# A change to a kernel

A Trainium2 kernel in raw Bass. Each change is traced through the code before it is run; then its result is given, and at the end why.

## The inputs

From the reference program:

~~~python
kernel_name = 'mk_gps_d2_gnn_r8_6f8a42'
~~~

The reference program's inputs, by name, type and shape:

~~~text
x: float32 [2500, 256]
src: int32 [80000]
dst: int32 [80000]
L0_gnn_W_l_f: float32 [128, 256]
L0_gnn_b_l_f: float32 [128]
L0_gnn_W_r_f: float32 [128, 256]
L0_gnn_W_l_b: float32 [128, 256]
L0_gnn_b_l_b: float32 [128]
L0_gnn_W_r_b: float32 [128, 256]
L0_gnn_gamma: float32 [256]
L0_gnn_beta: float32 [256]
L0_mix_Wqkv: float32 [768, 256]
L0_mix_bqkv: float32 [768]
L0_mix_Wproj: float32 [256, 256]
L0_mix_bproj: float32 [256]
L0_mix_temperature: float32 [1, 8, 1, 1]
L0_ffn_Wr: float32 [256, 8]
L0_ffn_W1s: float32 [256, 1024]
L0_ffn_b1s: float32 [1024]
L0_ffn_W2s: float32 [1024, 256]
L0_ffn_b2s: float32 [256]
L0_ffn_W1p: float32 [8, 256, 1024]
L0_ffn_b1p: float32 [8, 1024]
L0_ffn_W2p: float32 [8, 1024, 256]
L0_ffn_b2p: float32 [8, 256]
L1_gnn_gamma: float32 [256]
L1_gnn_beta: float32 [256]
L1_gnn_W_l: float32 [256, 256]
L1_gnn_b_l: float32 [256]
L1_gnn_W_r: float32 [256, 256]
L1_mix_w_qkv: float32 [1536, 256]
L1_mix_w_out: float32 [256, 512]
L1_mix_b_out: float32 [256]
L1_ffn_W_fx: float32 [256, 512]
L1_ffn_b_fx: float32 [512]
L1_ffn_W_x: float32 [256, 512]
L1_ffn_b_x: float32 [512]
L1_ffn_W_slice: float32 [64, 64]
L1_ffn_b_slice: float32 [64]
L1_ffn_W_q: float32 [64, 64]
L1_ffn_W_k: float32 [64, 64]
L1_ffn_W_v: float32 [64, 64]
L1_ffn_W_out: float32 [512, 256]
L1_ffn_b_out: float32 [256]
L1_ffn_temperature: float32 [1, 8, 1, 1]
~~~

## The kernel

This version passes the check below. Parts that the changes do not touch are left out, as marked.

~~~python
import concourse.bass as bass
from concourse import mybir
from contextlib import ExitStack
import numpy as np
class Steps:
    def __init__(self, eng, sem, base=0):
        self.eng, self.sem, self.base, self.n = eng, sem, base, 0
    def then(self, instruction):
        instruction.then_inc(self.sem, 1)
        self.n += 1
        self.eng.wait_ge(self.sem, self.base + self.n)
def graph_network(nc, a, out):
    fp32, bf16, fp16, i32 = mybir.dt.float32, mybir.dt.bfloat16, mybir.dt.float16, mybir.dt.int32
    ALU, ACT, AX = mybir.AluOpType, mybir.ActivationFunctionType, mybir.AxisListType
    ds = bass.ds
    N, C = a["x"].shape
    E = a["src"].shape[0]
    P = 128
    T = -(-N // P)
    NP = T * P
# ... lines 21 to 25 left out
    CH = E // P
# ... lines 27 to 32 left out
    def sb(stack, name, shape, dt=fp32):
        return stack.enter_context(nc.sbuf_tensor(name, shape, dt))
    live = []
    def sem(name):
        live.append(nc.alloc_semaphore(name))
        return live[-1]
# ... lines 39 to 44 left out
    with top:
# ... lines 46 to 49 left out
        identh = sb(top, "identh", [P, P], fp16)
# ... lines 51 to 58 left out
        A_dram = nc.dram_tensor("A_dram", [T, P, NP], fp16, kind="Internal").ap()
# ... lines 60 to 64 left out
        AT_dram = nc.dram_tensor("AT_dram", [T, P, T, P], fp16, kind="Internal").ap()
        def spread(ap, axis, n):
            shape = list(ap.shape)
            shape.insert(axis, n)
            return ap.unsqueeze(axis).broadcast_to(shape)
# ... lines 70 to 88 left out
        def norm_stage(tag, eps=1e-5, gamma=None, beta=None, counted=0, loads=(), router=None, zeroed=()):
# ... lines 90 to 103 left out
            with tmp, nc.Block() as block:
# ... lines 105 to 118 left out
                def _(dve):
# ... lines 120 to 151 left out
                    for b in range(NB):
# ... lines 153 to 155 left out
                        if gb is not None:
                            dve.wait_ge(s_gb, 32)
                            dve.wait_ge(s_norm, b * WT + WT)
                            dve.tensor_tensor(blk(XN, b), blk(XN, b), spread(gb[:, 0, :], 1, WT), ALU.mult).then_inc(s_affine, 1)
                            dve.wait_ge(s_affine, b * 2 + 1)
                            dve.tensor_tensor(blk(XN, b), blk(XN, b), spread(gb[:, 1, :], 1, WT), ALU.add).then_inc(s_affine, 1)
# ... lines 162 to 189 left out
                def _(pe):
                    def turn(t, h):
# ... lines 192 to 212 left out
                    for b in range(NB):
                        if b * CB >= NBANK:
                            pe.wait_ge(s_free, (b + 1) * CB - NBANK)
                        for k in range(WT):
# ... lines 217 to 221 left out
                            if b < NB - 1:
                                for h in range(CB):
                                    turn(t, h)
                        if b == NB - 1:
                            for h in range(CB):
                                for k in range(WT):
                                    turn(b * WT + k, h)
# ... lines 229 to 232 left out
        def graph_stage(keep):
            FQ, Q, SHIFT = 2, 2, 10
            WD = 32
            HD = WD // 2
            KW, HB, NW, XW, SB = WD * T, HD * T, NP // HD, P // WD, T // (P // WD)
            BLOCKS, HW, FETCH = NP // WD, NP // HD // 2, 4
            CHP = CH + FQ + Q
            ZH, ZN = 2 * P, T // 2
            FW, RT, CNT = 2 * P + 1, 2, 2 * P
            early = NB // 2
            SOON = ZN - 2 * early - 2
            ROOTS = 2 * early
            AHEAD = -(-(ZN - ROOTS) // 2)
            most = NW * (CH // Q + 1)
            BIAS = 1 << (Q * most).bit_length()
            assert most < 2 ** (31 - SHIFT) and CH < 1 << SHIFT and NW % FETCH == 0 and HW <= P
# ... lines 249 to 257 stand in the diff
            s_ats = [sem("at_stored0"), sem("at_stored1")]
            s_as = [sem("a_stored0"), sem("a_stored1")]
            s_x = [sem(f"x_loaded{b}") for b in range(NB)]
            s_wl, s_wr, s_bl, s_gp, s_pad = sem("wl_loaded"), sem("wr_loaded"), sem("linear_bias_loaded"), sem("constants"), sem("x_padded")
            s_wq, s_wn, s_gm, s_gr, s_ws = sem("wl_squared"), sem("wl_lengths"), sem("wl_longest"), sem("wl_root"), sem("wl_scaled")
            s_var, s_rt, s_norm = sem("x_variance"), sem("x_root"), sem("x_normed")
            s_xp, s_xt = sem("x_turned"), sem("x_turned_copied")
            s_z, s_zh, s_zr, s_zm = sem("z_product"), sem("z_high"), sem("z_raw"), sem("z_rest")
            s_rp, s_rc = sem("root_product"), sem("root_copied")
            s_fw, s_fc = sem("forward_summed"), sem("forward_copied")
            with tmp:
# ... lines 269 to 277 stand in the diff
                woff = sb(tmp, "window_offset", [P, BLOCKS + 1])
                mm = sb(tmp, "chunk_minmax", [GRP, 2, NG])
                wlo = sb(tmp, "window_low_i", [GRP, NW], i32)
                wlf = sb(tmp, "window_low", [GRP, 2, NW])
                cid = sb(tmp, "chunk_id_i", [GRP, NG], i32)
                cif = sb(tmp, "chunk_id", [GRP, 2, NG])
                hab = sb(tmp, "chunk_reach", [GRP, 2, NW, NG])
                val = sb(tmp, "chunk_value", [GRP, 2, NW, NG])
                rmx = sb(tmp, "range_max", [GRP, 2, NW])
                rcol = sb(tmp, "range_col", [HW, 4])
                rrow = sb(tmp, "range_row", [1, 6, NW + 1])
# ... lines 289 to 297 stand in the diff
                strip = [strips[:, k, :] for k in range(2)]
                low = strips[0:GRP, :, :].rearrange("p k n -> p (k n)").bitcast(i32).rearrange("p (j g e) -> p j g e", j=4, e=P)
                wl = sb(tmp, "wl", [P, CB, 2 * P])
                wr = sb(tmp, "wr", [P, CB, 2 * P])
                wsq = sb(tmp, "wl_squares", [P, CB, 2 * P])
                gz = sb(tmp, "z_scale", [P, 3])
                raw = [sb(tmp, f"z_raw{k}", [P, 2, 2 * P]) for k in range(2)]
                zb, AG, back, bl = keep
                def fetch(eng, w):
                    return eng.value_load(par[0:1, ds(w, 1)])
                def fetch_some(eng, w):
                    return list(nc.values_load_multi_w_load_instructions(par[0:1, w:w + FETCH], engines=[eng.engine])[1])
                def parts(eng, packed):
                    before = eng.compute_val((packed >> SHIFT) & (2 ** (31 - SHIFT) - 1))
                    offset = eng.compute_val((packed & (2 ** SHIFT - 1)) + BIAS - before * Q)
                    return nc.s_assert_within(before, 0, most, skip_runtime_bounds_check_because="it counts groups"), offset
                def load(eng, w):
                    return parts(eng, fetch(eng, w))
                def chunk(n, offset, q):
                    return nc.s_assert_within(n * Q + offset + (FQ + q - BIAS), 0, CHP - 1, skip_runtime_bounds_check_because=
                                              "a window ends at most FQ + Q chunks past its first, or Q - 1 past its last")
# ... lines 319 to 341 left out
                with nc.Block() as block:
# ... lines 343 to 366 left out
                    def _(pool):
                        pool.memset(X[:, T - 1, :], 0.0).then_inc(s_pad, 1)
                        pool.iota(iot[:, :], [[HD * T, 2], [1, T], [T, HD]], base=0, channel_multiplier=0).then_inc(s_io, 1)
# ... lines 370 to 372 left out
                        pool.iota(iow[:, :, :], [[1, P], [0, 2]], base=0, channel_multiplier=0, allow_small_or_imprecise_dtypes=True).then_inc(s_io, 1)
# ... lines 374 to 390 left out
                    def _(dve):
# ... lines 392 to 411 left out
                            dve.wait_ge(s_rt, n + 1)
                            st.then(dve.reciprocal(lnr[:, g], lnr[:, g]))
                            newton_rsqrt(dve, st, lnr[:, g], lnmv[:, 1, g], lnmv[:, 2, g])
                            if n:
                                dve.wait_ge(s_gp, 4)
                                st.then(dve.tensor_scalar(lnr[:, T - 1:T], lnr[:, T - 1:T], mask[:, 0:1], None, ALU.mult))
                        def normalise(tiles):
                            for t in tiles:
                                dve.tensor_scalar(XN[:, t, :], X[:, t, :], lnmv[:, 0, t:t + 1], lnr[:, t:t + 1],
                                                  ALU.subtract, ALU.mult).then_inc(s_norm, 1)
                        def range_step(instruction, tiles):
                            instruction.then_inc(s_ch, 1)
                            st.n += 1
# ... lines 425 to 431 stand in the diff
                        dve.tensor_copy(wlf[:, 0, :], wlo[:, :])
                        dve.tensor_scalar(wlf[:, 1, :], wlo[:, :], float(HD - 1), None, ALU.add)
                        dve.tensor_scalar(cif[:, 0, :], cid[:, :], -1.0, float(CH), ALU.mult, ALU.add)
                        dve.tensor_scalar(cif[:, 1, :], cid[:, :], 1.0, None, ALU.add)
                        stats(range(early))
                        moments(0, range(early))
                        dve.wait_ge(s_wn, 1)
                        st.then(dve.tensor_reduce(gz[:, 0:1], bank[6][:, 0:2 * P], AX.X, ALU.max))
                        dve.tensor_scalar(gz[:, 0:1], gz[:, 0:1], 1e-30, None, ALU.max).then_inc(s_gm, 1)
                        scales(0, range(early))
                        normalise(range(early * WT))
                        dve.wait_ge(s_gr, 1)
                        st.then(dve.tensor_scalar(back[:, :], gz[:, 1:2], 1.0 / HALF_SCALE, None, ALU.mult))
# ... lines 445 to 464 left out
                        dve.tensor_tensor(hab[:, 0, :, :], spread(wlf[:, 1, :], 2, NG), spread(mm[:, 0, :], 1, NW), ALU.is_ge)
                        st.then(dve.tensor_tensor(hab[:, 1, :, :], spread(wlf[:, 0, :], 2, NG), spread(mm[:, 1, :], 1, NW), ALU.is_le))
                        st.then(dve.tensor_tensor(hab[:, 0, :, :], hab[:, 0, :, :], hab[:, 1, :, :], ALU.mult))
                        dve.tensor_tensor(val[:, 0, :, :], hab[:, 0, :, :], spread(cif[:, 0, :], 1, NW), ALU.mult)
                        st.then(dve.tensor_tensor(val[:, 1, :, :], hab[:, 0, :, :], spread(cif[:, 1, :], 1, NW), ALU.mult))
# ... lines 470 to 473 left out
                        for n, z in enumerate((lowc, key)):
# ... lines 475 to 481 left out
                        range_step(dve.tensor_scalar(rrow[:, 2, 0:NW], rrow[:, 0, 0:NW], -1.0, float(CH), ALU.mult, ALU.add), rest.pop(0))
                        range_step(dve.tensor_scalar(rrow[:, 2, 0:NW], rrow[:, 2, 0:NW], float(CH - 1), None, ALU.min), rest.pop(0))
                        range_step(dve.scalar_tensor_tensor(out=rint[:, :], in0=rrow[:, 1, 0:NW], scalar=float(Q - 1 - FQ), in1=rrow[:, 2, 0:NW],
                                                            op0=ALU.add, op1=ALU.subtract), rest.pop(0))
                        range_step(dve.tensor_scalar(rint[:, :], rint[:, :], Q.bit_length() - 1, None, ALU.arith_shift_right), rest.pop(0))
                        dve.memset(rrow[:, 3, 0:1], 0.0)
                        dve.memset(rrow[:, 2, NW:NW + 1], 0.0)
                        dve.tensor_scalar(rrow[:, 3, 1:NW + 1], rint[:, :], 1.0, None, ALU.max)
                        range_step(dve.memset(rrow[:, 5, :], 1.0), rest.pop(0))
                        range_step(dve.tensor_tensor_scan(rrow[:, 4, :], rrow[:, 5, :], rrow[:, 3, :], 0.0, ALU.mult, ALU.add), rest.pop(0))
                        dve.tensor_copy(pari[:, 0, :], rrow[:, 2, :])
                        range_step(dve.tensor_copy(pari[:, 1, :], rrow[:, 4, :]), rest.pop(0))
                        range_step(dve.tensor_scalar(pari[:, 1, :], pari[:, 1, :], SHIFT, None, ALU.logical_shift_left), rest.pop(0))
                        dve.tensor_tensor(par[:, :], pari[:, 0, :], pari[:, 1, :], ALU.bitwise_or).then_inc(s_par, 1)
                        for tiles in rest:
                            normalise(tiles)
                        dve.wait_ge(s_par, 1)
                        dve.wait_ge(s_io, 5)
                        dve.sem_inc(s_low, 1)
# ... lines 501 to 522 stand in the diff
                            return following
                        windows_straight(dve, window)
                    @block.scalar
                    def _(act):
                        for d, x in enumerate("fb"):
                            act.dma_start(wl[:, :, d * P:(d + 1) * P], a[f"L0_gnn_W_l_{x}"].rearrange("(k p) o -> p k o", p=P)).then_inc(s_wl, 16)
                        for d, x in enumerate("fb"):
                            act.dma_start(wr[:, :, d * P:(d + 1) * P], a[f"L0_gnn_W_r_{x}"].rearrange("(k p) o -> p k o", p=P)).then_inc(s_wr, 16)
                            act.dma_start(bl[:, d * P:(d + 1) * P], rows(a[f"L0_gnn_b_l_{x}"])).then_inc(s_bl, 16)
                        act.wait_ge(s_wl, 32)
                        act.activation(wsq[:, :, :], wl[:, :, :], ACT.Square).then_inc(s_wq, 1)
                        def root(n, blocks):
                            g = slice(blocks[0] * WT, (blocks[-1] + 1) * WT)
                            act.wait_ge(s_var, n + 1)
# ... lines 537 to 566 left out
                        def shift(w, k):
                            act.activation(shifted[k][:, 0:CHP], lowc[:, :], ACT.Identity, bias=woff[:, ds(w, 1)]).then_inc(s_shift, 1)
                        def window(i, k, x, ranges, load_next):
                            before, _ = ranges
                            w = i * (2 * XW) + (k * XW + x)
                            following = load_next()
                            act.wait_ge(s_low, before + 1)
                            shift(w + 1, (x + 1) % 2)
                            begun = not isinstance(i, int) or i > 0
                            if begun or k or x:
                                copy(i, k, x - 1, before) if x else copy(i, k - 1, XW - 1, before) if k else copy(i - 1, 1, XW - 1, before)
                            if x == RT + 1 and isinstance(i, int) and ROOTS + i * 2 + k < ZN:
                                root_copy(ROOTS + i * 2 + k)
                            if x == 1 and begun:
                                forward_copy(i * 2 + (k - 2), k)
                            if not begun and k == 0 and x < SOON:
                                halves(ZN - SOON + x)
# ... lines 584 to 590 stand in the diff
                            act.activation(ats[k][:, :, x * WD:(x + 1) * WD].rearrange("p s (b d) -> p b s d", b=2),
                                           PS[:, 2 * (x % 2):2 * (x % 2) + 2, 0:HB].rearrange("p b (s d) -> p b s d", d=HD), ACT.Copy).then_inc(s_win, 1)
                            if not begun and not k:
                                return
                            copy_turned(t - 1, i - 1 if not k else i, 1 - k, x)
                        def copy_turned(t, i, k, x):
                            if x == 0 and not (isinstance(i, int) and i == 0):
                                act.wait_ge(s_as[k], i * 16)
                            act.wait_ge(s_tp, t * XW + (x + 1))
                            act.activation(strip[k][:, x * SB * P:(x + 1) * SB * P], bank[4 + x % 2][:, :].bitcast(fp16)[:, 0:SB * P], ACT.Copy).then_inc(s_ac, 1)
                        def forward_copy(t, k):
                            act.wait_ge(s_fw, t + 1)
                            act.activation(AG[:, ds(t, 1), :].rearrange("p t c -> p (t c)"), bank[6 + k][:, 0:FW], ACT.Copy).then_inc(s_fc, 1)
                        shift(0, 0)
                        halves(2 * early + 1)
                        turned(early + 2)
                        blocks_of_windows(act, window, AHEAD)
                        total = load(act, NW)[0]
                        copy(T // 2 - 1, 1, XW - 1, total)
                        for x in range(XW):
                            copy_turned(T - 1, T // 2 - 1, 1, x)
                        forward_copy(T - 2, 0)
# ... lines 613 to 620 stand in the diff
                        pe.wait_ge(s_gp, 4)
                        pe.wait_ge(s_wq, 1)
                        for c in range(CB):
                            last = pe.matmul(bank[6][:, 0:2 * P], onesf[:, :], wsq[:, c, :], start=c == 0, stop=c == CB - 1)
                        last.then_inc(s_wn, 1)
                        def turn_x(b):
                            if b:
                                pe.wait_ge(s_xt, CB * b)
                            for k in range(WT):
                                pe.wait_ge(s_norm, b * WT + k + 1)
                                for h in range(CB):
                                    last = pe.transpose(bank[6 + h][:, k * P:(k + 1) * P], XN[:, b * WT + k, h * P:(h + 1) * P], ident[:, :])
                            last.then_inc(s_xp, 1)
# ... lines 634 to 667 left out
                        pe.wait_ge(s_rng, 3)
                        for k in range(4):
                            pe.transpose(bank[5][0:1, k * HW:(k + 1) * HW], rcol[:, k:k + 1], ident[0:HW, 0:HW]).then_inc(s_tr, 1)
                        roots(ROOTS - 1)
                        pe.wait_ge(s_rc, ROOTS)
                        turn_x(early)
                        turn_x(early + 1)
                        product(2 * early)
                        product(2 * early + 1)
                        turn_x(early + 2)
                        pe.wait_ge(s_par, 1)
                        def window(i, k, x, h, ranges, load_next):
                            before, _ = ranges
# ... lines 681 to 698 stand in the diff
                            if block == 0 and h == 0:
                                soon(block)
                            with pe.Fori(before, following[0]) as n:
                                group(n)
                            if h == 0:
                                return following
                            if t >= 1:
                                turn(t - 1, 1 - k, x)
                                forward(t - 1, 1 - k, x)
                            if x == RT and ROOTS + t < ZN:
                                if t >= 2:
                                    pe.wait_ge(s_fc, t - 1)
                                roots(ROOTS + t)
# ... lines 712 to 718 left out
                        def turn(t, k, x):
# ... lines 720 to 723 left out
                            out3 = bank[4 + x % 2][:, :].bitcast(fp16).rearrange("p (s d) -> p s d", d=P)
# ... lines 725 to 736 left out
                        for x in range(XW):
                            turn(T - 1, 1, x)
                            forward(T - 1, 1, x)
        def backward_stage(keep, bn, loads):
# ... lines 741 to 756 left out
            with tmp:
                strips = [sb(tmp, f"back_strip{k}", [P, T, BT * P], fp16) for k in range(2)]
# ... lines 759 to 768 left out
                with nc.Block() as block:
# ... lines 770 to 784 left out
                    def _(pool):
                        for lo, hi in cuts:
                            pool.tensor_tensor(part(XN, 1, slice(lo, hi)), part(XN, 1, slice(lo, hi)), spread(bl[:, P:2 * P], 1, hi - lo), ALU.add).then_inc(s_bias, 1)
                    @block.tensor
                    def _(pe):
# ... lines 790 to 800 left out
                        def column_sums(src, d, g, final):
                            n = WT - final
                            last = pe.matmul(bank[6 + d][:, 0:n * P], onesf[:, :], src[:, g * WT:g * WT + n, :], start=g == 0, stop=False, skip_group_check=True)
                            if final:
                                last = pe.matmul(bank[6 + d][:, n * P:W], ones[:, :], src[:, T - 1, :], start=False, stop=True, skip_group_check=True)
                            return last
                        def back_columns(j):
# ... lines 808 to 810 left out
                            last = pe.matmul(bank[7][:, 0:n * P], onesf[:, :], part(XN, 1, slice(lo, lo + n)), start=j == 0, stop=False, skip_group_check=True)
                            if j == last_cut:
                                last = pe.matmul(bank[7][:, P:2 * P], ones[:, :], XN[:, T - 1, P:2 * P], start=False, stop=True, skip_group_check=True)
# ... lines 814 to 845 left out
                    def _(dve):
# ... lines 847 to 863 left out
                        def forward_h():
                            dve.tensor_tensor(part(XN, 0), part(XN, 0), spread(bl[:, 0:P], 1, T), ALU.add)
# ... lines 866 to 877 left out
                        def centre(d):
# ... lines 879 to 881 left out
                            for g in range(T // WT):
                                h = part(XN, d, four(g))
                                dve.tensor_tensor(h, h, spread(mean[:, d, :], 1, WT), ALU.subtract).then_inc(s_cen[d], 1)
# ... lines 885 to 907 left out
        def sage1_stage(sage, slices):
# ... lines 909 to 921 left out
            with tmp:
                zb = sb(tmp, "sg_z", [P, T, ZW], fp16)
                raw = [sb(tmp, f"sg_raw{k}", [P, C]) for k in range(2)]
                strips = [sb(tmp, f"sg_strip{k}", [P, T, P], fp16) for k in range(NBUF)]
# ... lines 926 to 931 left out
                with nc.Block() as block:
# ... lines 933 to 978 left out
                    def _(dve):
# ... lines 980 to 994 left out
                        def variance(n):
                            row_variance(dve, st, *CHAINS[n])
                            dve.sem_inc(s_var, 1)
# ... lines 998 to 1003 left out
                        for d in range(T):
                            last = strip(d)
                            if d == 1:
# ... lines 1007 to 1014 left out
                                for c in range(CB):
                                    last = dve.tensor_tensor(by_head(wf[:, c, :]), by_head(bank[c][:, :]), spread(tm[:, :], 2, G), ALU.mult)
                                st.then(last)
                            if d == 3:
                                dve.wait_ge(s_fold, IB + 1)
                                st.then(dve.tensor_tensor(by_head(bf[:, :]), by_head(bank[2][:, :]), spread(bsl[:, :], 1, I // G), ALU.add))
                                st.then(dve.tensor_tensor(by_head(bf[:, :]), by_head(bf[:, :]), spread(tm[:, :], 2, G), ALU.mult))
                                dve.sem_inc(s_pre, 1)
# ... lines 1023 to 1039 left out
                    def _(pe):
# ... lines 1041 to 1048 left out
                        def turn(first, end):
# ... lines 1050 to 1064 left out
                        for d in range(T):
# ... lines 1066 to 1080 left out
                            if d == 10:
                                pe.wait_ge(s_pre, 2)
                                turn(0, 4)
                                turn(4, 8)
                            if d == 18:
                                turn(8, 12)
                                turn(12, 16)
                        turn(16, 18)
# ... lines 1089 to 1129 left out
        def taylor_stage(weights, bn):
# ... lines 1131 to 1142 left out
            SB = [0, 1, 2, 3, 6, 7]
# ... lines 1144 to 1159 left out
            with tmp:
# ... lines 1161 to 1166 left out
                KK = [sb(tmp, f"ty_kk{k}", [P, G2, KVW]) for k in range(2)]
# ... lines 1168 to 1196 left out
                with nc.Block() as block:
                    @block.sync
                    def _(sp):
                        sp.wait_ge(s_io, 2)
                        for rows_dram, first in ((XS_dram, 0), (Y_dram, SURE)):
                            sp.dma_start(rows_dram[first * P:SLOTS * P, :].rearrange("(p t) (h c) -> p (t h) c", p=P, c=P),
                                         spread(zero[:, :], 1, (SLOTS - first) * CB)).then_inc(s_fill, 16)
# ... lines 1204 to 1221 left out
                    def _(pe):
# ... lines 1223 to 1232 left out
                        def turn(t):
# ... lines 1234 to 1242 left out
                        def moments(t):
                            k = t % 2
                            pe.wait_ge(s_k2, t + 1)
                            for g in range(G2):
                                flags = dict(start=False, stop=t == T - 1, skip_group_check=True)
                                if t == 0:
                                    pe.wait_ge(s_io, 2)
                                    pe.matmul(bank[6 + g][:, :], zero[:, :], wt[:, 0, 0:W], start=True, stop=False, skip_group_check=True)
# ... lines 1251 to 1255 left out
                        for t in range(T):
                            if t + 2 < T:
                                project(t + 2)
                            turn(t)
# ... lines 1260 to 1282 left out
                    def _(dve):
# ... lines 1284 to 1298 left out
                        def normalise(t):
# ... lines 1300 to 1316 left out
                            keys = KK[k][:, :, P:2 * P].rearrange("p g (h d) -> p g h d", d=D)
                            dve.tensor_tensor(keys, raw[k][:, C:2 * C].rearrange("p (g h d) -> p g h d", g=G2, d=D),
                                              spread(ss[k][:, 0, Hh:2 * Hh], 2, D).rearrange("p (g h) d -> p g h d", g=G2), ALU.mult).then_inc(s_kn, 1)
                            dve.tensor_tensor(by_head(QN[k][:, :]), by_head(raw[k][:, 0:C]), spread(ss[k][:, 0, 0:Hh], 2, D), ALU.mult).then_inc(s_kn, 1)
# ... lines 1321 to 1328 left out
                with nc.Block() as block:
                    @block.tensor
                    def _(pe):
# ... lines 1332 to 1339 left out
                        def sums(n):
                            t, g = n // G2, n % G2
                            for h in range(HG):
                                m = n * HG + h
                                pe.wait_ge(*made(m))
                                last = pe.matmul(bank[4 + g][h * D:(h + 1) * D, :], V[:, t, g, h * D:(h + 1) * D], FE[:, m % NF, :],
                                                 start=False, stop=False, skip_group_check=True)
                            last.then_inc(s_use, 1)
                        for g in range(G2):
                            pe.matmul(bank[4 + g][:, :], zero[:, :], wt[:, 0, 0:W], start=True, stop=False, skip_group_check=True)
# ... lines 1350 to 1361 left out
                        for g in range(G2):
                            pe.matmul(bank[4 + g][:, :], ndb[:, g, :], sel[:, :], start=False, stop=True, skip_group_check=True).then_inc(s_cor, 1)
# ... lines 1364 to 1423 left out
                with nc.Block() as block:
# ... lines 1425 to 1429 left out
                    def _(pool):
                        st = Steps(pool, s_bn)
                        for b in range(NB):
                            h, x = XN[:, b * WT:(b + 1) * WT, :], X[:, b * WT:(b + 1) * WT, :]
                            pool.tensor_tensor(x, x, spread(bp[:, :], 1, WT), ALU.add)
                            st.then(pool.tensor_tensor(h, h, spread(factor[:, :], 1, WT), ALU.mult))
                            st.then(pool.tensor_tensor(h, h, spread(vec_bn[:, 1, :], 1, WT), ALU.add))
# ... lines 1437 to 1439 left out
                    def _(pe):
# ... lines 1441 to 1448 left out
                        def products(s):
                            n, c = s // FC, s % FC
                            for h in range(HG):
                                m = s * HG + h
                                pe.wait_ge(*squared(p_fa, m))
                                last = pe.matmul(bank[4 + n % 2][h * D:(h + 1) * D, :], M[:, c, n % G2, h * D:(h + 1) * D], FE[:, m % NF, :],
                                                 start=False, stop=c == FC - 1, skip_group_check=True)
                            last.then_inc(p_use, 1)
                        def gram_and_linear(n):
# ... lines 1458 to 1463 left out
                            pe.matmul(bank[4 + n % 2][:, :], kvb[:, g, :], QT[:, g, cols_of(n)], start=True, stop=False, skip_group_check=True)
                        def diagonal(n):
                            pe.wait_ge(p_qq, n + 1)
                            pe.matmul(bank[4 + n % 2][:, :], dgb[:, n % G2, :], QQ[n % 2][:, :], start=False, stop=False, skip_group_check=True).then_inc(p_a, 1)
# ... lines 1468 to 1554 left out
        def experts_stage(held, arrived, la_weights):
# ... lines 1556 to 1582 left out
            with tmp:
# ... lines 1584 to 1602 left out
                def bounds(eng, e):
                    return (eng.value_load(tab[0:1, ds(e, 1)], min_val=0, max_val=SLOTS - 1),
                            eng.value_load(tab[0:1, ds(e + 1, 1)], min_val=1, max_val=SLOTS))
                with nc.Block() as block:
                    @block.sync
                    def _(sp):
# ... lines 1609 to 1611 left out
                        def store(e):
                            first, end = bounds(sp, e)
                            with sp.Fori(first, end) as t:
                                sp.wait_ge(s_rc, t + 2)
                                sp.dma_start(Y_dram[ds(t * P, P), :], XS[:, t, :]).then_inc(s_ys, 16)
# ... lines 1617 to 1631 left out
                        sp.sem_inc(s_yall, 1)
# ... lines 1633 to 1665 left out
                    def _(pe):
                        pe.wait_ge(s_c, 64)
                        pe.transpose(bank[7][:, 0:NX * FB], b1r[:, :], ident[0:NX * FB, 0:NX * FB]).then_inc(s_b, 1)
                        def shared(blocks, buf, arrived, routed_tiles=None):
                            with pe.Fori(*blocks) as b:
# ... lines 1671 to 1673 left out
                                for f in range(FB):
# ... lines 1675 to 1678 left out
                                    for c in range(CB):
                                        last = pe.matmul(bank[f % 6][:, :], w1[buf][:, c, f * P:(f + 1) * P], XT[:, c, ds(b * W, W)],
# ... lines 1681 to 1705 left out
                        pe.sem_inc(s_yf, WT)
                        pe.sem_inc(s_y, 1)
# ... lines 1708 to 1726 left out
                        pe.sem_inc(s_rg, 4)
                        pe.sem_inc(s_rc, 1)
                        pe.sem_inc(s_ry, 1)
# ... lines 1730 to 1745 left out
                    def _(act):
# ... lines 1747 to 1759 left out
                        def routed(e):
                            first, end = bounds(act, e)
                            with act.Fori(first, end) as t:
                                act.wait_ge(s_ry, t + 1)
                                for f in range(FB):
                                    act.wait_ge(s_rh, t * FB + (f + 1))
                                    act.activation(hid[:, f, 0:P], bank[f % 4][:, 0:P], ACT.Gelu, bias=b1[:, ds((e + 1) * FB + f, 1)]).then_inc(s_rg, 1)
# ... lines 1767 to 1784 left out
                    def _(dve):
# ... lines 1786 to 1793 left out
                        for k in range(K):
                            last = dve.tensor_tensor(sel[k][:, :, :], spread(iof[:, :], 1, T), spread(ixf[:, :, k], 2, NE), ALU.is_equal)
# ... lines 1796 to 1822 left out
                        st.then(dve.scalar_tensor_tensor(out=rank[:, :, :], in0=spread(ends[:, 2, 0:NE], 2, T), scalar=float(P), in1=rank[:, :, :],
# ... lines 1824 to 1832 left out
                        st.then(dve.tensor_tensor(X[:, :, :], X[:, :, :], spread(b2[:, 0, :], 1, T), ALU.add))
# ... lines 1834 to 1837 left out
                        with dve.Fori(0, NE) as e:
                            first, end = bounds(dve, e)
                            with dve.Fori(first, end) as t:
                                dve.wait_ge(s_ry, t + 2)
                                dve.tensor_tensor(XS[:, t, :], bank[4][:, 0:C], b2[:, ds(e + 1, 1), :].rearrange("p o c -> p (o c)"), ALU.add).then_inc(s_rc, 1)
# ... lines 1843 to 1853 left out
                        def variance(first, end):
                            row_variance(dve, st, first, end)
                            dve.sem_inc(s_var, 1)
# ... lines 1857 to 1859 left out
                        def normalise(t):
# ... lines 1861 to 1877 left out
                            keys = KK[k][:, :, P:2 * P].rearrange("p g (h d) -> p g h d", d=D)
                            dve.tensor_tensor(keys, raw[k][:, C:2 * C].rearrange("p (g h d) -> p g h d", g=G2, d=D),
                                              spread(ss[k][:, 0, Hh:2 * Hh], 2, D).rearrange("p (g h) d -> p g h d", g=G2), ALU.mult).then_inc(s_kn, 1)
                            dve.tensor_tensor(by_head(QN[k][:, :]), by_head(raw[k][:, 0:C]), spread(ss[k][:, 0, 0:Hh], 2, D), ALU.mult).then_inc(s_kn, 1)
# ... lines 1882 to 1889 left out
                with nc.Block() as block:
                    @block.tensor
                    def _(pe):
# ... lines 1893 to 1900 left out
                        def sums(n):
                            t, g = n // G2, n % G2
                            for h in range(HG):
                                m = n * HG + h
                                pe.wait_ge(*made(m))
                                last = pe.matmul(bank[4 + g][h * D:(h + 1) * D, :], V[:, t, g, h * D:(h + 1) * D], FE[:, m % NF, :],
                                                 start=False, stop=False, skip_group_check=True)
                            last.then_inc(s_use, 1)
                        for g in range(G2):
                            pe.matmul(bank[4 + g][:, :], zero[:, :], wt[:, 0, 0:W], start=True, stop=False, skip_group_check=True)
# ... lines 1911 to 1922 left out
                        for g in range(G2):
                            pe.matmul(bank[4 + g][:, :], ndb[:, g, :], sel[:, :], start=False, stop=True, skip_group_check=True).then_inc(s_cor, 1)
# ... lines 1925 to 1984 left out
                with nc.Block() as block:
# ... lines 1986 to 1990 left out
                    def _(pool):
                        st = Steps(pool, s_bn)
                        for b in range(NB):
                            h, x = XN[:, b * WT:(b + 1) * WT, :], X[:, b * WT:(b + 1) * WT, :]
                            pool.tensor_tensor(x, x, spread(bp[:, :], 1, WT), ALU.add)
                            st.then(pool.tensor_tensor(h, h, spread(factor[:, :], 1, WT), ALU.mult))
                            st.then(pool.tensor_tensor(h, h, spread(vec_bn[:, 1, :], 1, WT), ALU.add))
# ... lines 1998 to 2000 left out
                    def _(pe):
# ... lines 2002 to 2009 left out
                        def products(s):
                            n, c = s // FC, s % FC
                            for h in range(HG):
                                m = s * HG + h
                                pe.wait_ge(*squared(p_fa, m))
                                last = pe.matmul(bank[4 + n % 2][h * D:(h + 1) * D, :], M[:, c, n % G2, h * D:(h + 1) * D], FE[:, m % NF, :],
                                                 start=False, stop=c == FC - 1, skip_group_check=True)
                            last.then_inc(p_use, 1)
                        def gram_and_linear(n):
# ... lines 2019 to 2024 left out
                            pe.matmul(bank[4 + n % 2][:, :], kvb[:, g, :], QT[:, g, cols_of(n)], start=True, stop=False, skip_group_check=True)
                        def diagonal(n):
                            pe.wait_ge(p_qq, n + 1)
                            pe.matmul(bank[4 + n % 2][:, :], dgb[:, n % G2, :], QQ[n % 2][:, :], start=False, stop=False, skip_group_check=True).then_inc(p_a, 1)
# ... lines 2029 to 2115 left out
        def experts_stage(held, arrived, la_weights):
# ... lines 2117 to 2143 left out
            with tmp:
# ... lines 2145 to 2163 left out
                def bounds(eng, e):
                    return (eng.value_load(tab[0:1, ds(e, 1)], min_val=0, max_val=SLOTS - 1),
                            eng.value_load(tab[0:1, ds(e + 1, 1)], min_val=1, max_val=SLOTS))
                with nc.Block() as block:
                    @block.sync
                    def _(sp):
# ... lines 2170 to 2172 left out
                        def store(e):
                            first, end = bounds(sp, e)
                            with sp.Fori(first, end) as t:
                                sp.wait_ge(s_rc, t + 2)
                                sp.dma_start(Y_dram[ds(t * P, P), :], XS[:, t, :]).then_inc(s_ys, 16)
# ... lines 2178 to 2192 left out
                        sp.sem_inc(s_yall, 1)
# ... lines 2194 to 2226 left out
                    def _(pe):
                        pe.wait_ge(s_c, 64)
                        pe.transpose(bank[7][:, 0:NX * FB], b1r[:, :], ident[0:NX * FB, 0:NX * FB]).then_inc(s_b, 1)
                        def shared(blocks, buf, arrived, routed_tiles=None):
                            with pe.Fori(*blocks) as b:
# ... lines 2232 to 2234 left out
                                for f in range(FB):
# ... lines 2236 to 2239 left out
                                    for c in range(CB):
                                        last = pe.matmul(bank[f % 6][:, :], w1[buf][:, c, f * P:(f + 1) * P], XT[:, c, ds(b * W, W)],
# ... lines 2242 to 2266 left out
                        pe.sem_inc(s_yf, WT)
                        pe.sem_inc(s_y, 1)
# ... lines 2269 to 2287 left out
                        pe.sem_inc(s_rg, 4)
                        pe.sem_inc(s_rc, 1)
                        pe.sem_inc(s_ry, 1)
# ... lines 2291 to 2306 left out
                    def _(act):
# ... lines 2308 to 2320 left out
                        def routed(e):
                            first, end = bounds(act, e)
                            with act.Fori(first, end) as t:
                                act.wait_ge(s_ry, t + 1)
                                for f in range(FB):
                                    act.wait_ge(s_rh, t * FB + (f + 1))
                                    act.activation(hid[:, f, 0:P], bank[f % 4][:, 0:P], ACT.Gelu, bias=b1[:, ds((e + 1) * FB + f, 1)]).then_inc(s_rg, 1)
# ... lines 2328 to 2345 left out
                    def _(dve):
# ... lines 2347 to 2354 left out
                        for k in range(K):
                            last = dve.tensor_tensor(sel[k][:, :, :], spread(iof[:, :], 1, T), spread(ixf[:, :, k], 2, NE), ALU.is_equal)
# ... lines 2357 to 2383 left out
                        st.then(dve.scalar_tensor_tensor(out=rank[:, :, :], in0=spread(ends[:, 2, 0:NE], 2, T), scalar=float(P), in1=rank[:, :, :],
# ... lines 2385 to 2393 left out
                        st.then(dve.tensor_tensor(X[:, :, :], X[:, :, :], spread(b2[:, 0, :], 1, T), ALU.add))
# ... lines 2395 to 2398 left out
                        with dve.Fori(0, NE) as e:
                            first, end = bounds(dve, e)
                            with dve.Fori(first, end) as t:
                                dve.wait_ge(s_ry, t + 2)
                                dve.tensor_tensor(XS[:, t, :], bank[4][:, 0:C], b2[:, ds(e + 1, 1), :].rearrange("p o c -> p (o c)"), ALU.add).then_inc(s_rc, 1)
# ... lines 2404 to 2414 left out
                        def variance(first, end):
# ... lines 2416 to 2423 left out
                            dve.sem_inc(s_var, 1)
# ... lines 2425 to 2440 left out
                        for c in range(CB):
                            last = dve.tensor_tensor(by_la_head(la_wc[:, c, :]), by_la_head(la_wc[:, c, :]), spread(la_wm[:, c, :], 2, Dh), ALU.subtract)
# ... lines 2443 to 2478 left out
        def linear_attention_stage(weights, s_centred, sage):
# ... lines 2480 to 2494 left out
            with tmp:
# ... lines 2496 to 2510 left out
                with nc.Block() as block:
# ... lines 2512 to 2519 left out
                    def _(pe):
                        pe.wait_ge(s_centred, 1)
                        pe.wait_ge(s_z, 2)
                        pe.matmul(bank[4][:, :], zero[:, :], wc[:, 0, 0:W], start=True, stop=False, skip_group_check=True)
# ... lines 2524 to 2532 left out
                        def dots(t):
# ... lines 2534 to 2536 left out
                            for p in range(IB):
                                last = pe.matmul(bank[4][:, p * P:(p + 1) * P], V[k][:, p * P:(p + 1) * P], K[k][:, p * P:(p + 1) * P],
                                                 start=False, stop=t == T - 1, skip_group_check=True)
# ... lines 2540 to 2569 left out
                        def turn(b):
# ... lines 2571 to 2578 left out
                        for b in range(NB):
                            if b + 1 < NB:
                                project(b + 1)
                            turn(b)
# ... lines 2583 to 2616 left out
                    def _(dve):
                        st = Steps(dve, s_ch)
                        for t in range(T):
# ... lines 2620 to 2630 left out
                            dve.tensor_tensor(by_head(K[k][:, :]), by_head(bank[KV[t % DEEP][0]][:, :]), spread(ss[k][:, 2, 0:Hh], 2, Dh), ALU.mult).then_inc(s_k, 1)
# ... lines 2632 to 2664 left out
                        dve.sem_inc(s_var, 1)
# ... lines 2666 to 2676 left out
        def slice_stage(R, WTT, weights, folded):
            Hh, G = 8, a["L1_ffn_W_slice"].shape[1]
            D = a["L1_ffn_W_slice"].shape[0]
# ... lines 2680 to 2695 left out
            with tmp:
# ... lines 2697 to 2721 left out
                with nc.Block() as block:
# ... lines 2723 to 2846 left out
                    def _(dve):
                        st = Steps(dve, s_ch)
                        def before_exp(t):
# ... lines 2850 to 2854 left out
                            dve.tensor_tensor(by_head(lg[k][:, :]), by_head(lg[k][:, :]), spread(mx[k][:, 0, :], 2, G), ALU.subtract).then_inc(s_less, 1)
                        def after_exp(t):
# ... lines 2857 to 2860 left out
                            dve.tensor_tensor(by_head(pr[k][:, :]), by_head(pr[k][:, :]), spread(mx[k][:, 1, :], 2, G), ALU.mult).then_inc(s_p, 1)
                        row_variance(dve, st, *REST)
                        dve.sem_inc(s_var, 1)
# ... lines 2864 to 2897 left out
                        for q in range(2):
                            dve.tensor_tensor(at[half(q), :, :], own(bank[7], q), spread(am[half(q), 0, :], 2, G), ALU.subtract).then_inc(s_sm, 1)
# ... lines 2900 to 2907 left out
        with ExitStack() as attention:
# ... lines 2909 to 2912 left out
            with ExitStack() as part:
                keep = (sb(part, "z_halves", [P, T, 2, 2 * P + 2], fp16), sb(part, "forward_sums", [P, T, 2 * P + 1]), sb(part, "z_scale_back", [P, 1]), sb(part, "linear_bias", [P, 2 * P]))
# ... lines 2915 to 2960 left out
        with linear:
            part = linear
            D, G = a["L1_ffn_W_slice"].shape
# ... lines 2964 to 3016 left out
~~~

## The check

Each version is built for the chip and then run in the instruction-level simulator with its race detector on. The run must end, and the outputs must be finite and agree with the reference within bounds. A version can fail by a data race, a semaphore race, a deadlock, NaN or inf, wrong values, a read of memory that it has not written, or a refusal by the build. The simulator fills memory that was never written with NaN and refuses most reads of bytes that still belong to an earlier tile. The race detector takes semaphore waits and drains, with what follows from them, as order. Queue order serves between TensorE's matmuls and transposes, except in the row-tile case below; on another engine it does not order a compute instruction's write after an earlier compute instruction's read, whatever the distance. It also counts as data races, when nothing orders them, two engines on one PSUM bank and 32-partition quadrant, reads included; two matmuls from different row tiles of one tiling mode into one bank and quadrant; and two Pool instructions in which different Q7 cores both read or both write the same 16 partitions, the cores being counted from each operand's start partition. A wait on an engine's compute instruction covers its earlier compute instructions. Most reads of SBUF or PSUM bytes last written under another tensor's name are refused, padding included.

## Change 1, to the kernel above

~~~diff
--- before.py
+++ after.py
@@ -249,9 +249,7 @@
             tmp = ExitStack()
             s_ld, s_tr, s_ch = sem("edges_loaded"), sem("edges_transposed"), sem("edge_chain")
             s_io, s_par, s_rng = sem("edge_iotas"), sem("ranges_ready"), sem("range_steps")
-            s_key = [sem(f"chunk_ready{q}") for q in range(Q)]
-            s_used = [sem(f"chunk_used{q}") for q in range(Q)]
-            s_fkey = [sem(f"first_chunk_ready{q}") for q in range(FQ)]
+            s_key, s_used, s_fkey = sem("chunks_ready"), sem("chunks_used"), sem("first_chunks_ready")
             s_fused, s_flow = sem("first_chunks_used"), sem("first_lows_ready")
             s_low, s_shift = sem("lows_ready"), sem("lows_shifted")
             s_win, s_tp, s_ac = sem("windows_copied"), sem("blocks_turned"), sem("a_copied")
@@ -269,9 +267,9 @@
                 ei = sb(tmp, "edge_ints", [GRP, 2, NG, P], i32)
                 ef = sb(tmp, "edge_floats", [GRP, 5, NG, P])
                 lowc = sb(tmp, "edge_low", [P, CHP])
-                key = sb(tmp, "edge_keys", [P, CHP])
+                key = sb(tmp, "edge_keys", [P, CHP + 2], fp16)
                 iot = sb(tmp, "iota_ints", [P, KW], i32)
-                ioh = sb(tmp, "iota_keys", [P, KW], fp16)
+                ioh = sb(tmp, "iota_keys", [P, KW, Q], fp16)
                 iow = sb(tmp, "iota_low", [P, P, 2], fp16)
                 shifted = [sb(tmp, f"edge_low_shifted{k}", [P, CHP + 2], fp16) for k in range(2)]
                 woi = sb(tmp, "window_offset_ints", [P, BLOCKS + 1], i32)
@@ -289,9 +287,9 @@
                 rint = sb(tmp, "range_ints", [1, NW], i32)
                 pari = sb(tmp, "range_parts", [1, 2, NW + 1], i32)
                 par = sb(tmp, "ranges", [1, NW + 1], i32)
-                ohk = sb(tmp, "onehot_key", [P, Q, HB], bf16)
-                ohl = sb(tmp, "onehot_low", [P, P, Q], bf16)
-                fok = sb(tmp, "first_onehot_key", [P, FQ, HB], bf16)
+                ohk = sb(tmp, "onehot_key", [P, 2, HB * Q], bf16)
+                ohl = sb(tmp, "onehot_low", [P, 2, P * Q], bf16)
+                fok = sb(tmp, "first_onehot_key", [P, HB, FQ], bf16)
                 fol = sb(tmp, "first_onehot_low", [P, P, FQ], bf16)
                 ats = [sb(tmp, f"at_strip{k}", [P, T, P], fp16) for k in range(2)]
                 strips = sb(tmp, "a_strips", [P, 2, NP], fp16)
@@ -425,7 +423,7 @@
                             normalise(tiles)
                             dve.wait_ge(s_ch, st.n)
                         dve.wait_ge(s_io, 4)
-                        dve.tensor_copy(ioh[:, :], iot[:, :])
+                        dve.tensor_copy(ioh[:, :, :], spread(iot[:, :], 2, Q))
                         dve.tensor_copy(woff[:, :], woi[:, :])
                         for z in (lowc, key):
                             dve.memset(z[:, CH:CHP], -1.0)
@@ -501,22 +499,19 @@
                         def window(i, k, x, h, ranges, load_next):
                             before, offset = ranges
                             w = (i * (2 * XW) + k * XW + x) * 2 + h
-                            keys = ioh[:, h * HB:(h + 1) * HB]
+                            keys = ioh[:, h * HB:(h + 1) * HB, :]
                             def group(n):
-                                for q in range(Q):
-                                    if q == Q - 1:
-                                        dve.wait_ge(s_used[q], n + 1)
-                                        dve.tensor_tensor(ohl[:, :, :], iow[:, :, :], spread(shifted[x % 2][:, ds(chunk(n, offset, 0), Q)], 1, P), ALU.is_equal).then_inc(s_low, 1)
-                                    dve.wait_ge(s_used[q], n + 1)
-                                    dve.tensor_scalar(ohk[:, q, :], keys, key[:, ds(chunk(n, offset, q), 1)], None, ALU.is_equal).then_inc(s_key[q], 1)
+                                turn = dve.compute_val(n & 1)
+                                dve.wait_ge(s_used, n + 1)
+                                dve.tensor_tensor(ohk[:, ds(turn, 1), :].rearrange("p o (k q) -> p (o k) q", q=Q), keys, spread(key[:, ds(chunk(n, offset, 0), Q)], 1, HB), ALU.is_equal).then_inc(s_key, 1)
+                                dve.tensor_tensor(ohl[:, ds(turn, 1), :].rearrange("p o (k q) -> p (o k) q", q=Q), iow[:, :, :], spread(shifted[x % 2][:, ds(chunk(n, offset, 0), Q)], 1, P), ALU.is_equal).then_inc(s_low, 1)
                             if h == 0:
                                 dve.wait_ge(s_shift, w // 2 + 1)
                             dve.wait_ge(s_fused, w + 1)
                             dve.tensor_tensor(fol[:, :, :], iow[:, :, :], spread(shifted[x % 2][:, ds(chunk(before, offset, -FQ), FQ)], 1, P),
                                               ALU.is_equal).then_inc(s_flow, 1)
                             packed = load_next()
-                            for q in range(FQ):
-                                dve.tensor_scalar(fok[:, q, :], keys, key[:, ds(chunk(before, offset, q - FQ), 1)], None, ALU.is_equal).then_inc(s_fkey[q], 1)
+                            dve.tensor_tensor(fok[:, :, :], keys, spread(key[:, ds(chunk(before, offset, -FQ), FQ)], 1, HB), ALU.is_equal).then_inc(s_fkey, 1)
                             following = parts(dve, packed)
                             with dve.Fori(before, following[0]) as n:
                                 group(n)
@@ -584,7 +579,7 @@
                             return following
                         def copy(i, k, x, groups_done):
                             t = i * 2 + k
-                            act.wait_ge(s_used[Q - 1], groups_done + 1)
+                            act.wait_ge(s_used, groups_done + 2)
                             begun = not isinstance(i, int) or i > 0
                             if x == 0 and begun:
                                 act.wait_ge(s_ats[k], i * 16)
@@ -613,8 +608,7 @@
                         forward_copy(T - 1, 1)
                     @block.tensor
                     def _(pe):
-                        for q in range(Q):
-                            pe.sem_inc(s_used[q], 1)
+                        pe.sem_inc(s_used, 2)
                         pe.sem_inc(s_fused, 1)
                         pe.sem_inc(s_win, 2)
                         pe.sem_inc(s_ac, 2)
@@ -681,18 +675,20 @@
                             block = i * (2 * XW) + (k * XW + x)
                             into = bank[2 * (x % 2) + h][:, 0:HB]
                             def group(n):
+                                turn = pe.compute_val(n & 1)
+                                pe.wait_ge(s_key, n + 1)
                                 pe.wait_ge(s_low, n + 2)
                                 for q in range(Q):
-                                    pe.wait_ge(s_key[q], n + 1)
-                                    pe.matmul(into, ohl[:, :, q], ohk[:, q, :], start=False, stop=q == Q - 1, skip_group_check=True).then_inc(s_used[q], 1)
+                                    last = pe.matmul(into, ohl[:, ds(turn, 1), :].rearrange("p o (k q) -> p (o k) q", q=Q)[:, :, q], ohk[:, ds(turn, 1), :].rearrange("p o (k q) -> p (o k) q", q=Q)[:, :, q], start=False, stop=q == Q - 1, skip_group_check=True)
+                                last.then_inc(s_used, 1)
                             if h == 0:
                                 pe.wait_ge(s_win, block + 1)
                                 if block == 1:
                                     pe.wait_ge(s_zr, ZN - SOON)
                             pe.wait_ge(s_flow, 2 * block + h + 1)
+                            pe.wait_ge(s_fkey, 2 * block + h + 1)
                             for q in range(FQ):
-                                pe.wait_ge(s_fkey[q], 2 * block + h + 1)
-                                last = pe.matmul(into, fol[:, :, q], fok[:, q, :], start=q == 0, stop=False, skip_group_check=True)
+                                last = pe.matmul(into, fol[:, :, q], fok[:, :, q], start=q == 0, stop=False, skip_group_check=True)
                             last.then_inc(s_fused, 1)
                             following = parts(pe, load_next())
                             t = i * 2 + k
~~~

### Trace

1. The hunks in order.
   - Semaphores: lists `s_key[q]`, `s_used[q]`, `s_fkey[q]` become one semaphore each.
   - Buffers: `key` goes from fp32 [P, CHP] to fp16 [P, CHP+2]. `ioh` becomes [P, KW, Q].
   - Buffers: `ohk` is [P, 2, HB*Q], `ohl` [P, 2, P*Q], and `fok` [P, HB, FQ].
   - DVE setup: `ioh` is filled from `iot` spread over Q.
   - DVE window: one `tensor_tensor` builds both key one-hots, the slot is `n & 1`, and `fok` takes one instruction.
   - ACT `copy`: waits on `s_used` at `groups_done + 2`.
   - PE: starts `s_used` at 2, waits once per group, reads slot `n & 1`, and increments on the last matmul. `s_fkey` is waited on once.

2. Can fp16 hold the keys? The iota `[[HD * T, 2], [1, T], [T, HD]]` spans 0 to 2*HD*T-1 = KW-1. The output `bank[...][:, 0:HB]` lies in one bank of 512 fp32, so HB = 16*T <= 512, T <= 32 and KW <= 1024. Integers up to 2048 are exact in fp16, and so is -1. `ioh` was fp16 already. The lines that fill `key[:, 0:CH]` (475 to 481) are left out. Every edge key must equal one of these fixed iota values to be counted, so real keys are below 1024 and no rounding makes a false match.

3. Are the two extra columns of `key` read? `memset(z[:, CH:CHP], -1.0)` stops at CHP, so CHP and CHP+1 are unwritten. The new read is `ds(chunk(n, offset, 0), Q)`, columns c and c+1. The old code read `chunk(n, offset, 1)` = c+1 under the bound CHP-1, so c+1 <= CHP-1. The first-chunk read starts at `chunk(before, offset, -FQ)` and ends at the old q=1 column. `shifted` is written on 0:CHP only and is read with the same expressions. The pad columns only satisfy the static range, whose end is CHP-1+2 <= CHP+2.

4. Shapes. `keys` is [P, HB, 2], `spread(key[...], 1, HB)` is [P, HB, 2], and the output `ohk[:, ds(turn,1), :].rearrange(...)` is [P, HB, 2]. The merge (o k) has o of size 1 and step HB*2, while k has step 2 and count HB, so it is regular. For `ohl`, step 256 against 2*128 fits too. `fok` and `fol` have [P, HB, 2] and [P, P, 2]. PE picks `[:, :, q]`: stationary [P, 128] and moving [P, HB], both with step 2. q in the stationary and q in the moving operand name the same chunk, so the products pair correctly. All these operands are in SBUF and 16-bit, and an odd `key` column starts at a multiple of 2 bytes, which is its element size.

5. Slot reuse by hand. PE does `sem_inc(s_used, 2)`.
   - n=0: DVE waits 1, passes, and writes slot 0.
   - n=1: it waits 2, passes, and writes slot 1.
   - n=2: it waits 3, which needs group 0's last matmul, then writes slot 0.
   - Middle, n=101: it waits 102 = 2 + 100 groups, so groups 0 to 99 are finished, and slot 1 was last used by 99.
   - Last, n=M-1: it waits M, so groups to M-3 are finished, which includes the slot's owner.

   n continues over windows through `Fori(before, following[0])`, so parity does not restart. Both `ohk` and `ohl` sit behind this one wait. Matmuls complete in program order, so the increment on q=1 covers q=0.

6. PE side. At n=0 it waits `s_key` >= 1 and `s_low` >= 2. `s_low` has 1 from `dve.sem_inc(s_low, 1)`, so 2 means the first `ohl`. At n=101 the values are 102 and 103, reached only by that group's two instructions. DVE could post at most two groups ahead, but the waits name counts from one in-order engine, so no other increment can stand in. `s_used` likewise has only PE as source, with its initial 2 before any matmul.

7. Does the longer DVE lead break `shifted`? ACT overwrites `shifted[(x+1)%2]` after `wait_ge(s_low, before + 1)`. That count is 1 plus all groups before the block, and every one of those `ohl` reads is then complete. Earlier `fol` reads lie before those groups in the DVE queue and are covered. Each half-window has at least one group, from the `1.0 ... ALU.max`. DVE reads the new buffer only after `s_shift`. The bound depends on `s_low` rather than `s_used`, so the lead does no harm.

8. First one-hots. DVE waits `s_fused` >= w+1 before both `fol` and `fok`. PE starts it at 1 and adds one per half-window after its last first-chunk matmul. For w=0 it passes; w=1 needs the reads of w=0. PE waits `s_flow` and `s_fkey` >= 2*block+h+1, each incremented once per w = 2*block+h. The removed `s_fkey[q]` waits are thus both replaced by a count on the one instruction that writes both columns.

9. ACT evacuation. The old wait was 1 + groups_done on the last q. The new one is 2 + groups_done with an initial 2. For groups_done = 7 it waits 9, so groups 0 to 6 are done. The bank is read only after its last accumulation. The next overwrite remains under `s_win`.

10. Could the waits close a cycle? DVE at n needs group n-2, PE at n needs DVE's n, and ACT needs complete earlier blocks. DVE's requirement is weaker than before, and PE asks nothing later than the same group.

11. `turn` is assigned inside `group` only, so the outer PE call `turn(t - 1, 1 - k, x)` in `window` still finds the function. `compute_val` with a mask is already used in `parts`. Two register-held operands in one DVE instruction occur in `XS[:, t, :]` with `b2[:, ds(e + 1, 1), :]`. One `compute_val` more per traced group raises register use on DVE and PE; the Trainium skill does not say how many registers exist.

12. `ioh` is written by DVE after `s_io` >= 4. Later `range_step` and `st.then` waits on `s_ch` cover that earlier instruction before the windows read it.

13. Space. `low` views 2*NP fp16 as NP int32 = 4*NG*128, so NG = T/4. `ioh` and `ohk` each grow by 64*T bytes and `ohl` by 512, while `key` shrinks by about 2*CHP. At T=24 the growth is 3584 bytes before that saving. The total cannot be formed, since the allocations of the outer stack are left out.

14. Weighing. No race, shortfall or shape fault follows from the printed lines. The riskiest new access is the DVE write of `ohk` slot `n & 1` while PE may still read the other slot. It is closed by `dve.wait_ge(s_used, n + 1)` against the initial 2. What remains open is a refusal over registers or space, or a hidden use of fp32 `key`. The forecast is that the check passes.

Verdict before the run: it passes the check (chance of passing: 82 in 100).

### Result

The version passed the check.

## Why change 1 passed

A near version failed with a data race:

~~~text
RaceCondition: Single-core race (core 0)
READ(edge_keys_half) without proper synchronization with prior op WRITE(edge_keys_half) which is DVE instruction #117, but this READ is only synchronized with DVE instructions through #113.
Prior Instruction I-318 : DVE TensorCopy out=[dt.float16@edge_keys_half_set:[[631, 128], [1, 629]]] in=[dt.float32@edge_keys_set:[[629, 128], [1, 629]]] 
Current Instruction I-358 : DVE TensorTensor out=[dt.bfloat16@first_onehot_key_set:[[640, 128], [1, 640]]] in=[dt.float16@iota_keys_set:[[1280, 128], [1, 640]], dt.float16@edge_keys_half_set:R[DVE_tmp_359][[631, 128], [0, 320], [1, 2]]] op=AluOpType.is_equal  update:S[first_chunks_ready]++1
~~~

From that version to this one (the hunks that bear on the fault; 4 others are left out):

~~~diff
--- before.py
+++ after.py
@@ -268,8 +268,7 @@
                 ef = sb(tmp, "edge_floats", [GRP, 5, NG, P])
                 lowc = sb(tmp, "edge_low", [P, CHP])
-                key = sb(tmp, "edge_keys", [P, CHP])
+                key = sb(tmp, "edge_keys", [P, CHP + 2], fp16)
                 iot = sb(tmp, "iota_ints", [P, KW], i32)
                 ioh = sb(tmp, "iota_keys", [P, KW, Q], fp16)
-                keyh = sb(tmp, "edge_keys_half", [P, CHP + 2], fp16)
                 iow = sb(tmp, "iota_low", [P, P, 2], fp16)
                 shifted = [sb(tmp, f"edge_low_shifted{k}", [P, CHP + 2], fp16) for k in range(2)]
@@ -495,5 +494,4 @@
                         for tiles in rest:
                             normalise(tiles)
-                        dve.tensor_copy(keyh[:, 0:CHP], key[:, :])
                         dve.wait_ge(s_par, 1)
                         dve.wait_ge(s_io, 5)
@@ -504,7 +502,8 @@
                             keys = ioh[:, h * HB:(h + 1) * HB, :]
                             def group(n):
+                                turn = dve.compute_val(n & 1)
                                 dve.wait_ge(s_used, n + 1)
-                                dve.tensor_tensor(ohk[:, :, :], keys, spread(keyh[:, ds(chunk(n, offset, 0), Q)], 1, HB), ALU.is_equal).then_inc(s_key, 1)
-                                dve.tensor_tensor(ohl[:, :, :], iow[:, :, :], spread(shifted[x % 2][:, ds(chunk(n, offset, 0), Q)], 1, P), ALU.is_equal).then_inc(s_low, 1)
+                                dve.tensor_tensor(ohk[:, ds(turn, 1), :].rearrange("p o (k q) -> p (o k) q", q=Q), keys, spread(key[:, ds(chunk(n, offset, 0), Q)], 1, HB), ALU.is_equal).then_inc(s_key, 1)
+                                dve.tensor_tensor(ohl[:, ds(turn, 1), :].rearrange("p o (k q) -> p (o k) q", q=Q), iow[:, :, :], spread(shifted[x % 2][:, ds(chunk(n, offset, 0), Q)], 1, P), ALU.is_equal).then_inc(s_low, 1)
                             if h == 0:
                                 dve.wait_ge(s_shift, w // 2 + 1)
@@ -513,5 +512,5 @@
                                               ALU.is_equal).then_inc(s_flow, 1)
                             packed = load_next()
-                            dve.tensor_tensor(fok[:, :, :], keys, spread(keyh[:, ds(chunk(before, offset, -FQ), FQ)], 1, HB), ALU.is_equal).then_inc(s_fkey, 1)
+                            dve.tensor_tensor(fok[:, :, :], keys, spread(key[:, ds(chunk(before, offset, -FQ), FQ)], 1, HB), ALU.is_equal).then_inc(s_fkey, 1)
                             following = parts(dve, packed)
                             with dve.Fori(before, following[0]) as n:
~~~

The easiest place to break was the order between the last DVE write of the fp16 keys and the first `tensor_tensor` that reads them. DVE issue order gives none: the skill's Vector page says its DRAIN does not make a same-engine read-after-write safe.

The near version kept fp32 `key` and added `dve.tensor_copy(keyh[:, 0:CHP], key[:, :])` after the `normalise` loop. That copy had no increment. The following `dve.wait_ge(s_par, 1)` waits on the earlier `bitwise_or`, likely the #113 of the message. The copy is #117, so the `fok` read of `edge_keys_half` was unordered with it.

The passing version removes the copy and declares `key` itself as fp16. Its pad memset stands early in the block, and the loop `for n, z in enumerate((lowc, key))`, whose body is left out, precedes a chain of `range_step` calls. Each of these increments `s_ch` and runs `dve.wait_ge(s_ch, st.n)`. By the stated check rule, a wait on an engine's compute instruction covers its earlier compute instructions, so those waits and the one on `s_par` cover the key writes.

The two slots hold separately: `pe.sem_inc(s_used, 2)` with `dve.wait_ge(s_used, n + 1)` makes group n wait for group n-2, the previous owner of slot `n & 1`.

On a chip. No chip run of this version is shown, and a pass in the simulator leaves that open.

The trace in hindsight. Steps 5, 6 and 8 close the slot and one-hot handoffs correctly. The trace never asked what orders the writes of fp16 `key` before the `fok` read. Step 12 put that question only to `ioh`, and the same `range_step` waits answer it for `key`. Step 2 rested on left-out lines for the key values.



The message gives HB = 320 and CHP = 629, hence T = 20 and KW = 640, within the exact fp16 range. The growth of step 13 is then 64*20 + 64*20 + 512 = 3072 bytes, less 2516 - 1262 = 1254 for `key`: 1818 net. The pass settles the doubts about registers, space and a hidden use of fp32 `key` for build and simulator.

To carry over. When a change converts or copies a DVE operand, find a wait on that write or on a later DVE compute instruction, or an explicit drain, before the first read; a wait on an earlier instruction of the same engine does not cover it.
